# A change to a kernel

A Trainium2 kernel in raw Bass. Each change is traced through the code before it is run; then its result is given, and at the end why.

## The inputs

From the reference program:

~~~python
kernel_name = 'mk_conv_preact_d4_conv_nhwc384_d2d9ba'
~~~

The reference program's inputs, by name, type and shape:

~~~text
x: float32 [8, 8, 11, 384]
L0_conv_knowledge_mask: complex64 [8, 11, 384, 384]
L0_conv_polarization: float32 [8]
L0_conv_gauss_mean: float32 [8]
L0_conv_gauss_std: float32 [8]
L1_conv_knowledge_mask: complex64 [8, 11, 384, 384]
L1_conv_polarization: float32 [8]
L1_conv_gauss_mean: float32 [8]
L1_conv_gauss_std: float32 [8]
L2_conv_knowledge_mask: complex64 [8, 11, 384, 384]
L2_conv_polarization: float32 [8]
L2_conv_gauss_mean: float32 [8]
L2_conv_gauss_std: float32 [8]
L3_conv_knowledge_mask: complex64 [8, 11, 384, 384]
L3_conv_polarization: float32 [8]
L3_conv_gauss_mean: float32 [8]
L3_conv_gauss_std: float32 [8]
~~~

## The kernel

This version passes the check below. Parts that the changes do not touch are left out, as marked.

~~~python
import numpy as np
import concourse.bass as bass
import concourse.mybir as mybir
from contextlib import ExitStack
F32 = mybir.dt.float32
ALU = mybir.AluOpType
ACT = mybir.ActivationFunctionType
AX = mybir.AxisListType
B, N, C, S = 8, 8, 11, 384
LAYERS = 4
P = 128
BI = B * N
HALF = S // 2 + 1
REST = HALF - P
SCH = S // P
G, GE = 32, S // 32
TILES = N * C * LAYERS
RAW = 8
PIECE = 2
PIECES = -(-C // PIECE)
AHEAD = 5
SLOT = 256
TINY = 1e-17
GN_EPS = 1e-5
TWO_PI_HI = 6.28125
TWO_PI_LO = 2 * np.pi - 6.28125
ROUND = 12582912.0
COLS = {}
# ... lines 29 to 33 left out
NCONST = _at
def constants():
    t = np.zeros((P, NCONST), np.float32)
    def put(name, m):
        a = COLS[name][0]
        t[:m.shape[0], a:a + m.shape[1]] = m
    ri, b, i = np.meshgrid(np.arange(2), np.arange(B), np.arange(N), indexing="ij")
    ri, b, i = ri.ravel(), b.ravel(), i.ravel()
# ... lines 42 to 45 left out
    put("rows2", np.tile(np.eye(BI), (1, 2)))
# ... lines 47 to 58 left out
    idft = np.zeros((P, 2, 2, S))
# ... lines 60 to 62 left out
    return (t.astype(f), np.ascontiguousarray(dft.reshape(P, -1)).astype(f),
            np.ascontiguousarray(idft.reshape(P, -1)).astype(f))
def smear_layers(nc, x, masks, pols, means, stds, const_d, dft_d, idft_d, out):
    ctx = ExitStack()
    with ctx:
        def sb(name, *shape):
            return ctx.enter_context(nc.sbuf_tensor(name, list(shape), F32))
        def ps(name, *shape):
            return ctx.enter_context(nc.psum_tensor(name, list(shape), F32))
        def sem(name):
            return ctx.enter_context(nc.semaphore(name))
        raw = sb("raw", P, RAW, SCH, 2 * S)
        squares = sb("squares", P, SCH, 2 * S)
        qsum = sb("qsum", P, SCH, S)
        wT = sb("wT", P, 4, SCH, S)
        expT = sb("expT", P, 2, SCH, S)
        kmax = sb("kmax", P, 4, SCH)
        negk = sb("negk", P, 4, SCH)
        zsum = sb("zsum", P, 4, SCH)
        zinv = sb("zinv", P, SCH)
        En = sb("En", P, 2, 2, SCH, HALF)
        Et = sb("Et", P, 2, 2, SCH, HALF)
        szT = sb("szT", P, 2, SCH, 3 * B)
        szx = sb("szx", P, 2, 3 * BI)
        szrow = sb("szrow", P, 2, HALF)
        prod = sb("prod", P, 2, HALF)
        acc = sb("acc", P, 2, HALF)
        tmrow = sb("tmrow", 2 * B, N, HALF)
        tmall = sb("tmall", P, HALF)
        mixB = sb("mixB", P, P)
        mixrow = sb("mixrow", P, C, N)
        sig = sb("sig", P, SCH + 1, 3 * BI)
        sigY = sb("sigY", P, 2, 3 * BI)
        signext = sb("signext", P, SCH + 1, 3 * BI)
        xT = sb("xT", P, SCH, BI)
        xall = sb("xall", BI, C + 2, S)
        xn = sb("xn", P, S)
        scr = sb("scr", P, PIECE, S)
        gsum = sb("gsum", BI, C, G)
# ... lines 102 to 114 left out
        Yt = sb("Yt", P, 2, P)
# ... lines 116 to 118 left out
        idft = sb("idft", P, 2, 2, S)
# ... lines 120 to 128 left out
        QT = ps("QT", P, SCH, 512)
        PA = ps("PA", P, 1024)
        PB = ps("PB", P, 1024)
        X = ps("X", P, 512)
        def con(name, rows):
            a, n = COLS[name]
            return cst[0:rows, a:a + n]
        ident = con("ident", P)
        SM = X[:, 0:HALF]
        TM = X[0:2 * B, SLOT:SLOT + HALF]
# ... lines 139 to 142 left out
        qsum_ready = sem("qsum_ready")
        qT_ready = sem("qT_ready")
# ... lines 145 to 156 left out
        Et_ready = sem("Et_ready")
        smtm_ready = sem("smtm_ready")
        prod_ready = sem("prod_ready")
        tmrow_ready = sem("tmrow_ready")
        acc_done = sem("acc_done")
        Et_re_ready = sem("Et_re_ready")
# ... lines 163 to 184 left out
        sig_psum = sem("sig_psum")
        signext_ready = sem("signext_ready")
        sig_ready = sem("sig_ready")
        sigY_ready = sem("sigY_ready")
        y_steps = sem("y_steps")
        mixB_ready = sem("mixB_ready")
        tmall_ready = sem("tmall_ready")
        t1_psum = sem("t1_psum")
        ya_psum = sem("ya_psum")
        Yt_ready = sem("Yt_ready")
        y_psum = sem("y_psum")
        x_kept = sem("x_kept")
        pool_gate = sem("pool_gate")
        load_gate = sem("load_gate")
        dve_gate = sem("dve_gate")
        x_final = sem("x_final")
        stored = sem("stored")
        class Tally:
            def __init__(self, per_layer, per_c):
                self.per_layer, self.per_c, self.n, self.base = per_layer, per_c, 0, 0
            def layer(self, l):
                if isinstance(self.base, int):
                    self.start = self.base + self.n
                self.base, self.n = l * (self.per_layer + C * self.per_c) + self.start, 0
            def channel(self, c):
                assert self.n == self.per_layer, (self.n, self.per_layer)
                self.base, self.n = self.base + self.per_layer + c * self.per_c, 0
            def end(self):
                assert self.n == self.per_c, (self.n, self.per_c)
            def next(self):
                self.n += 1
                return self.base + (self.n - 1)
        from_one = (x_kept, szb_ready, y_psum, Et_ready, prod_ready, sig_psum, sig_ready, ya_psum, tmrow_ready,
                    smtm_ready, acc_done, xT_psum, mixB_ready, Yt_ready, t1_psum,
                    x_final, tmall_ready)
        def past(n):
            return n + 1
        def wait(eng, s, value):
            if not isinstance(value, int) or value > 0:
                eng.wait_ge(s, value)
        def prologue(step):
            for g in range(-AHEAD, 0):
                step(0, g)
        block = ctx.enter_context(nc.Block())
        @block.sync
        def _(eng):
            def load(l, n, j, t):
                eng.dma_start(raw[:, j % RAW, :, :],
                              masks[l][j, n].rearrange("(m p) f -> p m f", p=P)).then_inc(raw_loaded[j % RAW], 16)
            for s in from_one:
                eng.sem_inc(s, 1)
            load(0, 0, 0, 0)
            eng.dma_start(cst[:, :], const_d).then_inc(consts_loaded, 16)
            eng.dma_start(xall[:, 1:C + 1, :], x.rearrange("b i c s -> (b i) c s")).then_inc(consts_loaded, 16)
            for j in range(1, 4):
                load(0, 0, j, j)
            for k, par in enumerate((pols, means, stds)):
                for l in range(LAYERS):
                    eng.dma_start(pcol0[:, k, l:l + 1], par[l].rearrange("(i o) -> i o", o=1)).then_inc(consts_loaded, 16)
                    eng.dma_start(prow0[:, k, l, :], par[l].rearrange("(o i) -> o i", o=1)).then_inc(consts_loaded, 16)
            eng.dma_start(dft[:, :, :, :].rearrange("p a b s -> p (a b s)"), dft_d).then_inc(consts_loaded, 16)
            eng.dma_start(idft[:, :, :, :].rearrange("p a b s -> p (a b s)"), idft_d).then_inc(consts_loaded, 16)
            for j in range(4, RAW):
                load(0, 0, j, j)
            def refill(l, n, it):
                for j in range(N):
                    eng.wait_ge(Et_ready, past((it - 1) * N + j + 1))
                    load(l, n, j, 0)
            def gather(it, finishes):
                eng.wait_ge(tmrow_ready, past(it * N))
                eng.sem_inc(load_gate, 1)
                eng.wait_ge(t1_psum, past(finishes))
                for j in range(N):
                    eng.dma_start(tmall[j * 2 * B:(j + 1) * 2 * B, :], tmrow[:, j, :]).then_inc(tmall_ready, 16)
            for l in range(LAYERS):
                if l > 0:
                    refill(l, 0, l * C)
                    gather(l * C, l * C + l - 1)
                with eng.Fori(1, C) as n:
                    it = n + l * C
                    refill(l, n, it)
                    gather(it, it + l)
            for j in range(AHEAD):
                eng.wait_ge(Et_ready, past(TILES - N + j + 1))
                load(0, 0, j, 0)
            gather(LAYERS * C, LAYERS * C + LAYERS - 1)
            eng.wait_ge(x_final, past((C + 1) * LAYERS))
            eng.dma_start(out.rearrange("b i c s -> (b i) c s"), xall[:, 1:C + 1, :]).then_inc(stored, 16)
            eng.wait_ge(stored, 16)
            for j in range(AHEAD):
                eng.wait_ge(raw_loaded[j], 16 * (TILES // RAW + 1))
        N_CONST_LOADS = 4 + 2 * 3 * LAYERS
        @block.scalar
        def _(eng):
# ... lines 279 to 281 left out
            eng.wait_ge(trig_in, 1)
            eng.activation(pcol[:, 3:5, :], ptmp[:, 0:2, 0:LAYERS], ACT.Sin).then_inc(trig_out, 1)
            eng.wait_ge(trig_in, 2)
            eng.activation(prow[:, 3:5, :, :].rearrange("p a l i -> p a (l i)"), ptmp[:, :, :],
                           ACT.Sin).then_inc(trig_out, 1)
            eng.preload_act_table_set("natural_log_exp_and_others")
            def take_squares(t, j):
                eng.wait_ge(raw_loaded[j % RAW], (t - (j % RAW)) * 2 + 16)
                wait(eng, qsum_ready, t)
                eng.activation(squares[:, :, :], raw[:, j % RAW, :, :], ACT.Square).then_inc(squares_ready, 1)
            def inverse_magnitude(t, j):
                eng.wait_ge(qT_ready, t + 1)
                wait(eng, Et_ready, past(t - 3))
                w = wT[:, j % 4, :, :]
                eng.activation(w, QT[:, :, 0:S], ACT.Ln, bias=tiny2[:, 0:1]).then_inc(ln_done, 1)
                eng.wait_ge(ln_done, t + 1)
                eng.activation(w, w, ACT.Exp, scale=-0.5).then_inc(rinv_ready, 1)
            def exponentials(t, j):
                eng.wait_ge(negk_ready, t + 1)
                for k in range(SCH):
                    a = expT[:, j % 2, k, :]
                    e = eng.activation(a, a, ACT.Exp, bias=negk[:, j % 4, k:k + 1], accum_out=zsum[:, j % 4, k:k + 1])
                e.then_inc(exp_ready, 1)
            def rows_of_sz(t, j, c):
                eng.wait_ge(szb_ready, past(t + 1))
                eng.wait_ge(prod_ready, past(t))
                eng.activation(szrow[:, :, :], PA[:, 0:2 * HALF], ACT.Copy,
                               scale=mixcol[:, c, j:j + 1]).then_inc(szrow_ready, 1)
            def step(base, j, c=None):
                t = base + j
                if c is not None:
                    if j == 4:
                        fetch_x(c[1])
                    if j == 5:
                        fetch_sig(c[1], c[2])
                    rows_of_sz(t, j, c[0])
                if j + 2 >= 0:
                    exponentials(t + 2, j + 2)
                if j + 3 >= 0:
                    inverse_magnitude(t + 3, j + 3)
                take_squares(t + 5, j + 5)
            def fetch_x(f):
                eng.wait_ge(xT_psum, past(f + 1))
                eng.wait_ge(sig_psum, past(f))
                eng.activation(xT[:, :, :], PA[:, 0:S].rearrange("p (k r) -> p k r", r=P)[:, :, 0:BI],
                               ACT.Copy).then_inc(xT_ready, 1)
            def fetch_sig(f, copies):
                eng.wait_ge(sig_psum, past(f + 1))
                eng.wait_ge(sig_ready, past(copies))
                view = PB[:, 0:(SCH + 1) * 2 * BI].rearrange("p (a b) -> p a b", a=SCH + 1)
                eng.activation(signext[:, :, BI:3 * BI], view, ACT.Copy)
                eng.activation(signext[:, :, 0:BI], view[:, :, BI:2 * BI], ACT.Copy, scale=-1.0).then_inc(signext_ready, 1)
            prologue(step)
            with eng.Fori(0, LAYERS) as l:
                eng.wait_ge(mean_psum, l + 1)
                eng.activation(mean[:, :], PA[0:BI, 0:G], ACT.Copy).then_inc(mean_ready, 1)
                for k in range(PIECES):
                    n = min(PIECE, C - PIECE * k)
                    eng.wait_ge(centred, PIECES * l + k + 1)
                    eng.activation(scr[0:BI, 0:n, :], scr[0:BI, 0:n, :], ACT.Square).then_inc(centred_sq, 1)
                eng.wait_ge(var_psum, l + 1)
                eng.activation(rstd[:, :], PB[0:BI, 0:G], ACT.Ln, bias=gneps[0:BI, 0:1]).then_inc(act_done, 1)
                eng.wait_ge(act_done, 4 * l + 1)
                eng.activation(rstd[:, :], rstd[:, :], ACT.Exp, scale=-0.5).then_inc(rstd_ready, 1)
# ... lines 346 to 350 left out
                eng.activation(mixrow[:, :, :], mixrow[:, :, :], ACT.Exp, scale=-0.5).then_inc(mix_exp, 1)
                fetch_x(l * (C + 1))
                fetch_sig(l * (C + 1), l * C)
                with eng.Fori(0, C) as c:
                    it = l * C + c
                    for j in range(N):
                        if j == 0:
                            eng.wait_ge(mix_ready, l + 1)
                        step(it * N, j, (c, it + l + 1, it + 1))
        @block.gpsimd
        def _(eng):
            eng.wait_ge(consts_loaded, 16 * N_CONST_LOADS)
            def sum_squares(t):
                eng.wait_ge(squares_ready, t + 1)
                wait(eng, qT_ready, t)
                v = squares[:, :, :].rearrange("p m (t r) -> p m t r", r=2)
                eng.tensor_tensor(qsum[:, :, :], v[:, :, :, 0], v[:, :, :, 1], ALU.add).then_inc(qsum_ready, 1)
            def weights(t, j):
                eng.wait_ge(exp_ready, t + 1)
                w, e = wT[:, j % 4, :, :], expT[:, j % 2, :, :]
                eng.tensor_tensor(w[:, 0:2, :], w[:, 0:2, :], e[:, 0:2, :], ALU.mult)
                eng.tensor_tensor(w[:, 2, 0:HALF], w[:, 2, 0:HALF], e[:, 2, 0:HALF], ALU.mult).then_inc(w_ready, 1)
            def sum_over_j(t, j, f):
                eng.wait_ge(prod_ready, past(t + 1))
                if j == 0:
                    eng.wait_ge(ya_psum, past(f + 1))
                    eng.sem_inc(pool_gate, 1)
                    eng.tensor_copy(acc[:, :, :], prod[:, :, :]).then_inc(acc_done, 1)
                else:
                    eng.wait_ge(acc_done, past(t))
                    eng.tensor_tensor(acc[:, :, :], acc[:, :, :], prod[:, :, :], ALU.add).then_inc(acc_done, 1)
            def step(base, j, f=None):
                t = base + j
                if f is not None and j > 0:
                    sum_over_j(t - 1, j - 1, f)
                if j + 4 >= 0:
                    sum_squares(t + 4)
                if j + 2 >= 0:
                    weights(t + 2, j + 2)
            prologue(step)
            with eng.Fori(0, LAYERS) as l:
                with eng.Fori(0, C) as c:
                    it = l * C + c
                    f = it + l
                    for j in range(N):
                        if j == 2:
                            eng.wait_ge(mix_ready, l + 1)
                            eng.wait_ge(t1_psum, past(f + 1))
                            eng.tensor_tensor(
                                mixB[:, :].rearrange("p (r i) -> p r i", i=N),
                                con("same", P).rearrange("p (r i) -> p r i", i=N),
                                mixrow[:, c, :].unsqueeze(1).to_broadcast([P, 2 * B, N]),
                                ALU.mult).then_inc(mixB_ready, 1)
                        step(it * N, j, f)
                    sum_over_j(it * N + N - 1, N - 1, f)
        @block.tensor
        def _(eng):
            def turn(out, in_):
                k = in_.shape[0]
                return eng.transpose(out, in_, cst[0:k, 0:k])
            eng.wait_ge(consts_loaded, 16 * N_CONST_LOADS)
            eng.matmul(PA[:, 0:3 * LAYERS], con("spread8", N), pcol0[:, :, :], start=True, stop=True)
            eng.matmul(PA[:, 64:64 + 3 * LAYERS * N], con("ones", 1), prow0[:, :, :, :],
                       start=True, stop=True).then_inc(params_ready, 1)
            def rows_of_sz(t):
                eng.wait_ge(szT_ready, t + 1)
                eng.wait_ge(Et_re_ready, t + 1)
                for u in range(2):
                    for k, n in ((0, P), (1, REST)):
                        last = turn(PA[:, u * HALF + k * P:u * HALF + k * P + n], szx[0:n, k, (1 - u) * BI:(3 - u) * BI])
                last.then_inc(szb_ready, 1)
            def transpose_squares(t):
                eng.wait_ge(qsum_ready, t + 1)
                wait(eng, kmax_done, t)
                for k in range(SCH):
                    for m in range(SCH):
                        last = turn(QT[:, k, m * P:(m + 1) * P], qsum[:, m, k * P:(k + 1) * P])
                last.then_inc(qT_ready, 1)
            def transpose_weights(t, j):
                eng.wait_ge(w_ready, t + 1)
                wait(eng, Et_ready, past(t))
                for m in range(SCH):
                    for k, n in ((0, P), (1, REST)):
                        last = turn(PB[:, m * SLOT + k * P:m * SLOT + k * P + n], wT[0:n, j % 4, k, m * P:(m + 1) * P])
                last.then_inc(wN_ready, 1)
            def transpose_raw(t, j, ri):
                if ri == 0:
                    wait(eng, szrow_ready, t)
                else:
                    eng.wait_ge(En_ready, t + 1)
                bank = (PA, PB)[ri]
                v = raw[:, j % RAW, :, :].rearrange("p m (t r) -> p m t r", r=2)
                for k in range(SCH):
                    for m, n in ((0, P), (1, REST)):
                        last = turn(bank[:, k * SLOT + m * P:k * SLOT + m * P + n], v[0:n, m, k * P:(k + 1) * P, ri])
                last.then_inc(rT_ready, 1)
            def products_sm(t, j):
                eng.wait_ge(En_ready, t + 1)
                wait(eng, prod_ready, past(t))
                wait(eng, tmrow_ready, past(t))
                for m in range(SCH):
                    for ri in range(2):
                        eng.matmul(SM, sig[:, m, (1 - ri) * BI:(3 - ri) * BI], En[:, j % 2, ri, m, :],
                                   start=(m == 0 and ri == 0), stop=(m == SCH - 1 and ri == 1))
            def products_tm(t, j):
                eng.wait_ge(Et_ready, past(t + 1))
                for k in range(SCH):
                    for ri in range(2):
                        last = eng.matmul(TM, szT[:, j % 2, k, (1 - ri) * B:(3 - ri) * B], Et[:, j % 2, ri, k, :],
                                          start=(k == 0 and ri == 0), stop=(k == SCH - 1 and ri == 1))
                last.then_inc(smtm_ready, 1)
            def step(base, j, it=None, f=None):
                t = base + j
                if j == 0:
                    transpose_squares(t + 3)
                if it is not None:
                    between(t, j, it, f)
                if it is not None:
                    if j == 0:
                        eng.wait_ge(signext_ready, f + 1)
                        eng.wait_ge(sig_ready, past(it + 1))
                    rows_of_sz(t)
                if j + 1 >= 0:
                    transpose_weights(t + 1, j + 1)
                if it is not None:
                    products_sm(t, j)
                if j + 1 >= 0:
                    transpose_raw(t + 1, j + 1, 0)
                    transpose_raw(t + 1, j + 1, 1)
                if j + 3 >= 0 and j != 0:
                    transpose_squares(t + 3)
                if it is not None:
                    products_tm(t, j)
            def fetch_x(f):
                eng.wait_ge(xn_ready, f + 1)
                for k in range(SCH):
                    last = turn(PA[:, k * P:(k + 1) * P], xn[:, k * P:(k + 1) * P])
                last.then_inc(xT_psum, 1)
            def fetch_sig(f):
                eng.wait_ge(xT_ready, f + 1)
                for m in range(SCH + 1):
                    s0 = m * P if m < SCH else REST
                    for ri in range(2):
                        for k in range(SCH):
                            last = eng.matmul(PB[:, (2 * m + ri) * BI:(2 * m + ri + 1) * BI], dft[:, k, ri, s0:s0 + P],
                                              xT[:, k, :], start=(k == 0), stop=(k == SCH - 1))
                last.then_inc(sig_psum, 1)
            def finish_smears(it):
                eng.wait_ge(mixB_ready, past(it))
                eng.wait_ge(tmall_ready, past(16 * N * it))
                for k, s0 in ((0, 0), (1, REST)):
                    last = eng.matmul(PA[:, k * P:(k + 1) * P], tmall[:, s0:s0 + P], mixB[:, :], start=True, stop=True)
                last.then_inc(t1_psum, 1)
                eng.wait_ge(acc_done, past(it * N))
                for k, s0 in ((0, 0), (1, REST)):
                    for ri in range(2):
                        a = k * P + ri * BI
                        last = eng.matmul(PB[:, a:a + BI], acc[:, ri, s0:s0 + P], con("fold", P)[:, ri * BI:(ri + 1) * BI],
                                          start=True, stop=True)
                last.then_inc(ya_psum, 1)
            def finish_y(f):
                eng.wait_ge(Yt_ready, past(f + 1))
                for k in range(2):
                    for ri in range(2):
                        last = eng.matmul(PA[0:BI, 0:S], Yt[:, k, ri * BI:(ri + 1) * BI], idft[:, k, ri, :],
                                          start=(k == 0 and ri == 0), stop=(k == 1 and ri == 1))
                last.then_inc(y_psum, 1)
            def between(t, j, it, f):
                if j == 1:
                    eng.wait_ge(Et_re_ready, t + 1)
                    eng.wait_ge(Et_ready, past(t + 1))
                    finish_smears(it)
                    eng.wait_ge(Yt_ready, past(f + 1))
                if j == 2:
                    eng.wait_ge(Et_re_ready, t + 1)
                    finish_y(f)
                    eng.wait_ge(x_final, past(f + 1))
                if j == 4:
                    eng.wait_ge(Et_re_ready, t + 1)
                    fetch_x(f + 1)
                    eng.wait_ge(xT_ready, f + 2)
                if j == 5:
                    eng.wait_ge(Et_ready, past(t + 1))
                    fetch_sig(f + 1)
                    eng.wait_ge(signext_ready, f + 2)
            eng.wait_ge(params_read, 1)
            prologue(step)
            with eng.Fori(0, LAYERS) as l:
                eng.wait_ge(gtot_ready, l + 1)
                eng.wait_ge(Et_re_ready, l * C * N + 1)
                eng.wait_ge(x_final, past(l * (C + 1)))
                eng.matmul(PA[0:BI, 0:G], con("groupmean", P), gtot[:, :], start=True, stop=True).then_inc(mean_psum, 1)
                eng.wait_ge(vtot_ready, l + 1)
                eng.wait_ge(Et_ready, past(l * C * N + 1))
                eng.matmul(PB[0:BI, 0:G], con("groupmean", P), gtot[:, :], start=True, stop=True).then_inc(var_psum, 1)
                eng.wait_ge(dchot_ready, l + 1)
                eng.matmul(PA[:, 0:C * N], con("samebatch", BI), dchot[:, :, :], start=True, stop=True)
                eng.matmul(PA[:, 96:96 + C], con("rows2", BI), dc[:, :], start=True, stop=True)
                eng.matmul(PA[:, 128:128 + C * N], con("batchof", BI), dchot[:, :, :], start=True, stop=True)
                eng.matmul(PA[:, 224:224 + C], con("nodeof", BI), dc[:, :], start=True, stop=True).then_inc(nb_psum, 1)
                fetch_x(l * (C + 1))
                fetch_sig(l * (C + 1))
                with eng.Fori(0, C) as c:
                    it = l * C + c
                    for j in range(N):
                        step(it * N, j, it, it + l)
                eng.wait_ge(Et_re_ready, (l + 1) * C * N + 1)
                eng.wait_ge(Et_ready, past((l + 1) * C * N + 1))
                finish_smears((l + 1) * C)
                finish_y(l * (C + 1) + C)
        @block.vector
        def _(eng):
            chain = Tally(per_layer=18, per_c=2 * N + 1)
            def then(ins):
                n = chain.next()
                ins.then_inc(dve_done, 1)
                eng.wait_ge(dve_done, n + 1)
# ... lines 568 to 578 left out
            for k, (src, dst, n, w) in enumerate(((PA[:, 0:3 * LAYERS], pcol[:, 0:3, :], P, LAYERS),
# ... lines 580 to 594 left out
                then(eng.tensor_scalar(turns, turns, -1.0, np.pi / 2, ALU.mult, ALU.add))
                eng.tensor_scalar(turns, turns, 1.0, None, ALU.mult).then_inc(trig_in, 1)
                eng.wait_ge(trig_out, k + 1)
            eng.tensor_copy(zinv[:, 0:1], tiny2[:, :]).then_inc(params_read, 1)
            def magnitudes(t, j):
                eng.wait_ge(rinv_ready, t + 1)
                wait(eng, w_ready, t - 1)
                eng.sem_inc(dve_gate, 1)
                for k in range(SCH):
                    last = eng.tensor_tensor_reduce(expT[:, j % 2, k, :], QT[:, k, 0:S], wT[:, j % 4, k, :], 1.0, 0.0,
                                                    ALU.mult, ALU.max, kmax[:, j % 4, k:k + 1])
                last.then_inc(kmax_done, 1)
                eng.wait_ge(kmax_done, t + 1)
                eng.tensor_scalar(negk[:, j % 4, :], kmax[:, j % 4, :], -1.0, None, ALU.mult).then_inc(negk_ready, 1)
            def scaled_signal(t, j):
                eng.wait_ge(exp_ready, t + 1)
                eng.wait_ge(szb_ready, past(t))
                then(eng.reciprocal(zinv[:, :], zsum[:, j % 4, :]))
                v = sig[:, 0:SCH, :].rearrange("p k (q i) -> p k q i", i=N)[:, :, :, j]
                then(eng.tensor_tensor(szT[:, j % 2, :, :], v, zinv[:, :].unsqueeze(2).to_broadcast([P, SCH, 3 * B]), ALU.mult))
                eng.tensor_copy(szx[:, :, :].rearrange("p k (q i) -> p k q i", i=N),
                                szT[:, j % 2, 0:2, :].unsqueeze(3).to_broadcast([P, 2, 3 * B, N])).then_inc(szT_ready, 1)
            def view(bank):
                return bank[:, 0:SCH * SLOT].rearrange("p (k s) -> p k s", s=SLOT)[:, :, 0:HALF]
            def mask_natural(t, j):
                eng.wait_ge(wN_ready, t + 1)
                wait(eng, smtm_ready, past(t - 1))
                v = raw[:, j % RAW, :, :].rearrange("p m (t r) -> p m t r", r=2)
                eng.scalar_tensor_tensor(En[:, j % 2, 0, :, :], v[:, :, 0:HALF, 0], TINY, view(PB), ALU.add, ALU.mult)
                eng.tensor_tensor(En[:, j % 2, 1, :, :], v[:, :, 0:HALF, 1], view(PB), ALU.mult).then_inc(En_ready, 1)
            def mask_transposed(t, j, ri):
                eng.wait_ge(rT_ready, 2 * t + ri + 1)
                w = wT[:, j % 4, :, 0:HALF]
                if ri == 0:
                    eng.scalar_tensor_tensor(Et[:, j % 2, 0, :, :], view(PA), TINY, w, ALU.add, ALU.mult).then_inc(Et_re_ready, 1)
                else:
                    eng.tensor_tensor(Et[:, j % 2, 1, :, :], view(PB), w, ALU.mult).then_inc(Et_ready, 1)
            def products(t, j):
                eng.wait_ge(smtm_ready, past(t + 1))
                eng.wait_ge(szrow_ready, t + 1)
                wait(eng, acc_done, past(t))
                eng.tensor_tensor(prod[:, :, :], szrow[:, :, :], SM.unsqueeze(1).to_broadcast([P, 2, HALF]),
                                  ALU.mult).then_inc(prod_ready, 1)
                if j == 0:
                    eng.wait_ge(tmall_ready, past(16 * t))
                    eng.sem_inc(dve_gate, 1)
                eng.tensor_copy(tmrow[:, j, :], TM).then_inc(tmrow_ready, 1)
            def finish_smears(f):
                eng.wait_ge(t1_psum, past(f + 1))
                t1 = PA[:, 0:2 * P].rearrange("p (k q) -> p k q", k=2)
                for ri in range(2):
                    eng.tensor_tensor(Yt[:, :, ri * BI:(ri + 1) * BI], t1[:, :, ri * BI:(ri + 1) * BI],
                                      sigY[:, :, BI:2 * BI], ALU.mult)
                eng.tensor_tensor(Ytmp[:, :, 0:BI], t1[:, :, BI:2 * BI], sigY[:, :, 0:BI], ALU.mult)
                eng.tensor_tensor(Ytmp[:, :, BI:2 * BI], t1[:, :, 0:BI], sigY[:, :, 2 * BI:3 * BI],
                                  ALU.mult).then_inc(y_steps, 1)
                eng.wait_ge(y_steps, 2 * f + 1)
                eng.tensor_tensor(Yt[:, :, :], Yt[:, :, :], Ytmp[:, :, :], ALU.add).then_inc(y_steps, 1)
                eng.wait_ge(y_steps, 2 * f + 2)
                eng.wait_ge(ya_psum, past(f + 1))
                eng.tensor_tensor(Yt[:, :, :], Yt[:, :, :], PB[:, 0:2 * P].rearrange("p (k q) -> p k q", k=2),
                                  ALU.add).then_inc(Yt_ready, 1)
            def finish_x(f, row):
                eng.wait_ge(y_psum, past(f + 1))
                eng.wait_ge(x_kept, past(f))
                eng.tensor_tensor(xall[:, row, :], xall[:, row, :], PA[0:BI, 0:S], ALU.add).then_inc(x_final, 1)
            def keep_signal(f):
                eng.wait_ge(Yt_ready, past(f))
                eng.sem_inc(dve_gate, 1)
                eng.tensor_copy(sigY[:, :, :], sig[:, 0:SCH + 1:SCH, :]).then_inc(sigY_ready, 1)
            def step(base, j, it=None, f=None, row=None):
                t = base + j
                if it is not None:
                    if j > 0:
                        products(t - 1, j - 1)
                    if j == 0:
                        scaled_signal(t, j)
                if j + 2 >= 0:
                    magnitudes(t + 2, j + 2)
                if it is not None:
                    if j == 1:
                        finish_smears(f)
                    if j == 2:
                        finish_x(f, row)
                if j + 1 >= 0:
                    mask_natural(t + 1, j + 1)
                    mask_transposed(t + 1, j + 1, 0)
                    mask_transposed(t + 1, j + 1, 1)
                if it is not None and j < N - 1:
                    scaled_signal(t + 1, j + 1)
            def fetch(f, c):
                wait(eng, xT_psum, past(f))
                def gv(a):
                    return a.rearrange("p (g e) -> p g e", e=GE)
                def gb(a):
                    return a.unsqueeze(2).to_broadcast([BI, G, GE])
                then(eng.tensor_tensor(gv(xn[0:BI, :]), gv(xall[:, c + 1, :]), gb(mean[:, :]), ALU.subtract))
                eng.tensor_tensor(gv(xn[0:BI, :]), gv(xn[0:BI, :]), gb(rstd[:, :]), ALU.mult).then_inc(xn_ready, 1)
                eng.wait_ge(xn_ready, f + 1)
                eng.scalar_tensor_tensor(xall[:, c + 1, :], xn[0:BI, :], keep[:, :].unsqueeze(2)[:, c, :], xall[:, c + 1, :],
                                         ALU.mult, ALU.add).then_inc(x_kept, 1)
            eng.wait_ge(consts_loaded, 16 * N_CONST_LOADS)
            prologue(step)
            with eng.Fori(0, LAYERS) as l:
                chain.layer(l)
                xg = xall[:, 1:C + 1, :].rearrange("p c (g e) -> p c g e", e=GE)
                then(eng.tensor_reduce(gsum[:, :, :], xg, AX.X, ALU.add))
                eng.tensor_reduce(gtot[0:BI, :], gsum[:, :, :].rearrange("p c g -> p g c"), AX.X, ALU.add).then_inc(gtot_ready, 1)
                eng.wait_ge(mean_ready, l + 1)
                for k in range(PIECES):
# ... lines 705 to 710 left out
                    then(eng.tensor_reduce(vpart[:, k, :], v.rearrange("p c g e -> p g c e"), AX.XY, ALU.add))
                eng.tensor_reduce(gtot[0:BI, :], vpart[:, :, :].rearrange("p k g -> p g k"), AX.X, ALU.add).then_inc(vtot_ready, 1)
                eng.wait_ge(rstd_ready, l + 1)
                then(eng.scalar_tensor_tensor(gtmp[:, :, :], mean[:, :].unsqueeze(1).to_broadcast([BI, C, G]), -float(GE),
# ... lines 715 to 730 left out
                eng.tensor_scalar(mixcol[:, :, :], mixcol[:, :, :], lcol[:, 1:2], None, ALU.mult)
                wait(eng, mixB_ready, past(l * C))
                mr = mixrow[:, :, :]
                then(eng.tensor_tensor(mr, nbj, xj[:, :].unsqueeze(2).to_broadcast([P, C, N]), ALU.mult))
                def row(k):
                    return lrow[:, k, :].unsqueeze(1).to_broadcast([P, C, N])
                then(eng.scalar_tensor_tensor(mr, mr, 1.0 / S, row(0), ALU.mult, ALU.subtract))
                eng.tensor_tensor(mr, mr, row(1), ALU.mult).then_inc(corr_ready, 1)
                eng.wait_ge(act_done, 4 * l + 4)
                eng.wait_ge(mix_exp, l + 1)
                then(eng.tensor_reduce(keep[:, 0:C], mixcol[0:BI, :, :], AX.X, ALU.add))
                eng.tensor_scalar(keep[:, 0:C], keep[:, 0:C], -1.0 / N, 1.0, ALU.mult, ALU.add)
                eng.tensor_scalar(mixcol[:, :, :], mixcol[:, :, :], lcol[:, 2:3], None, ALU.mult)
                eng.tensor_tensor(mr, mr, row(2), ALU.mult).then_inc(mix_ready, 1)
                eng.wait_ge(mix_ready, l + 1)
                fetch(l * (C + 1), 0)
                with eng.Fori(0, C) as c:
# ... lines 748 to 751 left out
                    eng.wait_ge(sigY_ready, f + 1)
                    eng.wait_ge(signext_ready, f + 1)
                    eng.tensor_copy(sig[:, :, :], signext[:, :, :]).then_inc(sig_ready, 1)
                    eng.wait_ge(sig_ready, past(it + 1))
# ... lines 756 to 765 left out
                finish_x(f, C)
                eng.wait_ge(x_final, past(f + 1))
_PARAMS = ("knowledge_mask", "polarization", "gauss_mean", "gauss_std")
def kernel(**inputs):
# ... lines 770 to 773 left out
    def give(name, a):
        arrays[name] = np.ascontiguousarray(a)
        return nc.dram_tensor(name, arrays[name].shape, F32, kind="ExternalInput").ap()
# ... lines 777 to 785 left out
    out = nc.dram_tensor("out", (B, N, C, S), F32, kind="ExternalOutput").ap()
# ... lines 787 to 790 left out
~~~

## The check

Each version is built for the chip and then run in the instruction-level simulator with its race detector on. The run must end, and the outputs must be finite and agree with the reference within bounds. A version can fail by a data race, a semaphore race, a deadlock, NaN or inf, wrong values, a read of memory that it has not written, or a refusal by the build. The simulator fills memory that was never written with NaN and refuses most reads of bytes that still belong to an earlier tile.

## Change 1, to the kernel above

~~~diff
--- before.py
+++ after.py
@@ -73,7 +73,7 @@
             return ctx.enter_context(nc.semaphore(name))
         raw = sb("raw", P, RAW, SCH, 2 * S)
         squares = sb("squares", P, SCH, 2 * S)
-        qsum = sb("qsum", P, SCH, S)
+        qsum = sb("qsum", P, 2, SCH, S)
         wT = sb("wT", P, 4, SCH, S)
         expT = sb("expT", P, 2, SCH, S)
         kmax = sb("kmax", P, 4, SCH)
@@ -87,7 +87,7 @@
         szrow = sb("szrow", P, 2, HALF)
         prod = sb("prod", P, 2, HALF)
         acc = sb("acc", P, 2, HALF)
-        tmrow = sb("tmrow", 2 * B, N, HALF)
+        tmrow = sb("tmrow", 2 * B, 2, HALF)
         tmall = sb("tmall", P, HALF)
         mixB = sb("mixB", P, P)
         mixrow = sb("mixrow", P, C, N)
@@ -188,7 +188,7 @@
         sigY_ready = sem("sigY_ready")
         y_steps = sem("y_steps")
         mixB_ready = sem("mixB_ready")
-        tmall_ready = sem("tmall_ready")
+        tm_gathered = [sem(f"tm_gathered{k}") for k in range(2)]
         t1_psum = sem("t1_psum")
         ya_psum = sem("ya_psum")
         Yt_ready = sem("Yt_ready")
@@ -216,7 +216,7 @@
                 return self.base + (self.n - 1)
         from_one = (x_kept, szb_ready, y_psum, Et_ready, prod_ready, sig_psum, sig_ready, ya_psum, tmrow_ready,
                     smtm_ready, acc_done, xT_psum, mixB_ready, Yt_ready, t1_psum,
-                    x_final, tmall_ready)
+                    x_final, *tm_gathered)
         def past(n):
             return n + 1
         def wait(eng, s, value):
@@ -246,28 +246,28 @@
             eng.dma_start(idft[:, :, :, :].rearrange("p a b s -> p (a b s)"), idft_d).then_inc(consts_loaded, 16)
             for j in range(4, RAW):
                 load(0, 0, j, j)
-            def refill(l, n, it):
+            def gather(it, j, finishes):
+                eng.wait_ge(tmrow_ready, past((it - 1) * N + j + 1))
+                if j == 0:
+                    eng.sem_inc(load_gate, 1)
+                    eng.wait_ge(t1_psum, past(finishes))
+                eng.dma_start(tmall[j * 2 * B:(j + 1) * 2 * B, :], tmrow[:, j % 2, :]).then_inc(tm_gathered[j % 2], 16)
+            def refill(l, n, it, finishes):
                 for j in range(N):
                     eng.wait_ge(Et_ready, past((it - 1) * N + j + 1))
                     load(l, n, j, 0)
-            def gather(it, finishes):
-                eng.wait_ge(tmrow_ready, past(it * N))
-                eng.sem_inc(load_gate, 1)
-                eng.wait_ge(t1_psum, past(finishes))
-                for j in range(N):
-                    eng.dma_start(tmall[j * 2 * B:(j + 1) * 2 * B, :], tmrow[:, j, :]).then_inc(tmall_ready, 16)
+                    gather(it, j, finishes)
             for l in range(LAYERS):
                 if l > 0:
-                    refill(l, 0, l * C)
-                    gather(l * C, l * C + l - 1)
+                    refill(l, 0, l * C, l * C + l - 1)
                 with eng.Fori(1, C) as n:
                     it = n + l * C
-                    refill(l, n, it)
-                    gather(it, it + l)
+                    refill(l, n, it, it + l)
             for j in range(AHEAD):
                 eng.wait_ge(Et_ready, past(TILES - N + j + 1))
                 load(0, 0, j, 0)
-            gather(LAYERS * C, LAYERS * C + LAYERS - 1)
+            for j in range(N):
+                gather(LAYERS * C, j, LAYERS * C + LAYERS - 1)
             eng.wait_ge(x_final, past((C + 1) * LAYERS))
             eng.dma_start(out.rearrange("b i c s -> (b i) c s"), xall[:, 1:C + 1, :]).then_inc(stored, 16)
             eng.wait_ge(stored, 16)
@@ -323,7 +323,7 @@
             def fetch_x(f):
                 eng.wait_ge(xT_psum, past(f + 1))
                 eng.wait_ge(sig_psum, past(f))
-                eng.activation(xT[:, :, :], PA[:, 0:S].rearrange("p (k r) -> p k r", r=P)[:, :, 0:BI],
+                eng.activation(xT[:, :, :], PB[:, 0:S].rearrange("p (k r) -> p k r", r=P)[:, :, 0:BI],
                                ACT.Copy).then_inc(xT_ready, 1)
             def fetch_sig(f, copies):
                 eng.wait_ge(sig_psum, past(f + 1))
@@ -360,11 +360,11 @@
         @block.gpsimd
         def _(eng):
             eng.wait_ge(consts_loaded, 16 * N_CONST_LOADS)
-            def sum_squares(t):
+            def sum_squares(t, j):
                 eng.wait_ge(squares_ready, t + 1)
-                wait(eng, qT_ready, t)
+                wait(eng, qT_ready, t - 1)
                 v = squares[:, :, :].rearrange("p m (t r) -> p m t r", r=2)
-                eng.tensor_tensor(qsum[:, :, :], v[:, :, :, 0], v[:, :, :, 1], ALU.add).then_inc(qsum_ready, 1)
+                eng.tensor_tensor(qsum[:, j % 2, :, :], v[:, :, :, 0], v[:, :, :, 1], ALU.add).then_inc(qsum_ready, 1)
             def weights(t, j):
                 eng.wait_ge(exp_ready, t + 1)
                 w, e = wT[:, j % 4, :, :], expT[:, j % 2, :, :]
@@ -384,7 +384,7 @@
                 if f is not None and j > 0:
                     sum_over_j(t - 1, j - 1, f)
                 if j + 4 >= 0:
-                    sum_squares(t + 4)
+                    sum_squares(t + 4, j + 4)
                 if j + 2 >= 0:
                     weights(t + 2, j + 2)
             prologue(step)
@@ -419,12 +419,12 @@
                     for k, n in ((0, P), (1, REST)):
                         last = turn(PA[:, u * HALF + k * P:u * HALF + k * P + n], szx[0:n, k, (1 - u) * BI:(3 - u) * BI])
                 last.then_inc(szb_ready, 1)
-            def transpose_squares(t):
+            def transpose_squares(t, j):
                 eng.wait_ge(qsum_ready, t + 1)
                 wait(eng, kmax_done, t)
                 for k in range(SCH):
                     for m in range(SCH):
-                        last = turn(QT[:, k, m * P:(m + 1) * P], qsum[:, m, k * P:(k + 1) * P])
+                        last = turn(QT[:, k, m * P:(m + 1) * P], qsum[:, j % 2, m, k * P:(k + 1) * P])
                 last.then_inc(qT_ready, 1)
             def transpose_weights(t, j):
                 eng.wait_ge(w_ready, t + 1)
@@ -461,30 +461,27 @@
                 last.then_inc(smtm_ready, 1)
             def step(base, j, it=None, f=None):
                 t = base + j
-                if j == 0:
-                    transpose_squares(t + 3)
                 if it is not None:
                     between(t, j, it, f)
                 if it is not None:
                     if j == 0:
-                        eng.wait_ge(signext_ready, f + 1)
                         eng.wait_ge(sig_ready, past(it + 1))
                     rows_of_sz(t)
+                    products_sm(t, j)
+                    before_weights(j, it, f)
                 if j + 1 >= 0:
                     transpose_weights(t + 1, j + 1)
-                if it is not None:
-                    products_sm(t, j)
+                    transpose_raw(t + 1, j + 1, 0)
+                if j + 3 >= 0:
+                    transpose_squares(t + 3, j + 3)
                 if j + 1 >= 0:
-                    transpose_raw(t + 1, j + 1, 0)
                     transpose_raw(t + 1, j + 1, 1)
-                if j + 3 >= 0 and j != 0:
-                    transpose_squares(t + 3)
                 if it is not None:
                     products_tm(t, j)
             def fetch_x(f):
                 eng.wait_ge(xn_ready, f + 1)
                 for k in range(SCH):
-                    last = turn(PA[:, k * P:(k + 1) * P], xn[:, k * P:(k + 1) * P])
+                    last = turn(PB[:, k * P:(k + 1) * P], xn[:, k * P:(k + 1) * P])
                 last.then_inc(xT_psum, 1)
             def fetch_sig(f):
                 eng.wait_ge(xT_ready, f + 1)
@@ -497,14 +494,15 @@
                 last.then_inc(sig_psum, 1)
             def finish_smears(it):
                 eng.wait_ge(mixB_ready, past(it))
-                eng.wait_ge(tmall_ready, past(16 * N * it))
+                for slot in tm_gathered:
+                    eng.wait_ge(slot, past(8 * N * it))
                 for k, s0 in ((0, 0), (1, REST)):
-                    last = eng.matmul(PA[:, k * P:(k + 1) * P], tmall[:, s0:s0 + P], mixB[:, :], start=True, stop=True)
+                    last = eng.matmul(PB[:, k * P:(k + 1) * P], tmall[:, s0:s0 + P], mixB[:, :], start=True, stop=True)
                 last.then_inc(t1_psum, 1)
                 eng.wait_ge(acc_done, past(it * N))
                 for k, s0 in ((0, 0), (1, REST)):
                     for ri in range(2):
-                        a = k * P + ri * BI
+                        a = 512 + k * P + ri * BI
                         last = eng.matmul(PB[:, a:a + BI], acc[:, ri, s0:s0 + P], con("fold", P)[:, ri * BI:(ri + 1) * BI],
                                           start=True, stop=True)
                 last.then_inc(ya_psum, 1)
@@ -512,26 +510,30 @@
                 eng.wait_ge(Yt_ready, past(f + 1))
                 for k in range(2):
                     for ri in range(2):
-                        last = eng.matmul(PA[0:BI, 0:S], Yt[:, k, ri * BI:(ri + 1) * BI], idft[:, k, ri, :],
+                        last = eng.matmul(PB[0:BI, 0:S], Yt[:, k, ri * BI:(ri + 1) * BI], idft[:, k, ri, :],
                                           start=(k == 0 and ri == 0), stop=(k == 1 and ri == 1))
                 last.then_inc(y_psum, 1)
             def between(t, j, it, f):
+                if j in (1, 2, 4, 5):
+                    eng.wait_ge(Et_ready, past(t + 1))
                 if j == 1:
-                    eng.wait_ge(Et_re_ready, t + 1)
-                    eng.wait_ge(Et_ready, past(t + 1))
                     finish_smears(it)
+                if j == 2:
+                    finish_y(f)
+                if j == 4:
+                    fetch_x(f + 1)
+                if j == 5:
+                    fetch_sig(f + 1)
+            def before_weights(j, it, f):
+                if j == 0:
+                    eng.wait_ge(signext_ready, f + 1)
+                if j == 1:
                     eng.wait_ge(Yt_ready, past(f + 1))
                 if j == 2:
-                    eng.wait_ge(Et_re_ready, t + 1)
-                    finish_y(f)
                     eng.wait_ge(x_final, past(f + 1))
                 if j == 4:
-                    eng.wait_ge(Et_re_ready, t + 1)
-                    fetch_x(f + 1)
                     eng.wait_ge(xT_ready, f + 2)
                 if j == 5:
-                    eng.wait_ge(Et_ready, past(t + 1))
-                    fetch_sig(f + 1)
                     eng.wait_ge(signext_ready, f + 2)
             eng.wait_ge(params_read, 1)
             prologue(step)
@@ -635,13 +637,12 @@
                 wait(eng, acc_done, past(t))
                 eng.tensor_tensor(prod[:, :, :], szrow[:, :, :], SM.unsqueeze(1).to_broadcast([P, 2, HALF]),
                                   ALU.mult).then_inc(prod_ready, 1)
-                if j == 0:
-                    eng.wait_ge(tmall_ready, past(16 * t))
-                    eng.sem_inc(dve_gate, 1)
-                eng.tensor_copy(tmrow[:, j, :], TM).then_inc(tmrow_ready, 1)
+                eng.wait_ge(tm_gathered[j % 2], past(8 * (t - j % 2)))
+                eng.sem_inc(dve_gate, 1)
+                eng.tensor_copy(tmrow[:, j % 2, :], TM).then_inc(tmrow_ready, 1)
             def finish_smears(f):
                 eng.wait_ge(t1_psum, past(f + 1))
-                t1 = PA[:, 0:2 * P].rearrange("p (k q) -> p k q", k=2)
+                t1 = PB[:, 0:2 * P].rearrange("p (k q) -> p k q", k=2)
                 for ri in range(2):
                     eng.tensor_tensor(Yt[:, :, ri * BI:(ri + 1) * BI], t1[:, :, ri * BI:(ri + 1) * BI],
                                       sigY[:, :, BI:2 * BI], ALU.mult)
@@ -652,12 +653,12 @@
                 eng.tensor_tensor(Yt[:, :, :], Yt[:, :, :], Ytmp[:, :, :], ALU.add).then_inc(y_steps, 1)
                 eng.wait_ge(y_steps, 2 * f + 2)
                 eng.wait_ge(ya_psum, past(f + 1))
-                eng.tensor_tensor(Yt[:, :, :], Yt[:, :, :], PB[:, 0:2 * P].rearrange("p (k q) -> p k q", k=2),
+                eng.tensor_tensor(Yt[:, :, :], Yt[:, :, :], PB[:, 512:512 + 2 * P].rearrange("p (k q) -> p k q", k=2),
                                   ALU.add).then_inc(Yt_ready, 1)
             def finish_x(f, row):
                 eng.wait_ge(y_psum, past(f + 1))
                 eng.wait_ge(x_kept, past(f))
-                eng.tensor_tensor(xall[:, row, :], xall[:, row, :], PA[0:BI, 0:S], ALU.add).then_inc(x_final, 1)
+                eng.tensor_tensor(xall[:, row, :], xall[:, row, :], PB[0:BI, 0:S], ALU.add).then_inc(x_final, 1)
             def keep_signal(f):
                 eng.wait_ge(Yt_ready, past(f))
                 eng.sem_inc(dve_gate, 1)
@@ -669,13 +670,12 @@
                         products(t - 1, j - 1)
                     if j == 0:
                         scaled_signal(t, j)
-                if j + 2 >= 0:
-                    magnitudes(t + 2, j + 2)
-                if it is not None:
                     if j == 1:
                         finish_smears(f)
                     if j == 2:
                         finish_x(f, row)
+                if j + 2 >= 0:
+                    magnitudes(t + 2, j + 2)
                 if j + 1 >= 0:
                     mask_natural(t + 1, j + 1)
                     mask_transposed(t + 1, j + 1, 0)
~~~

### Trace

1. The hunks, in order:
- `qsum` becomes `[P,2,SCH,S]`, `tmrow` becomes `[2B,2,HALF]`.
- `tmall_ready` becomes two semaphores `tm_gathered[0..1]`, both in `from_one`.
- Sync: `gather` is per tile inside `refill`; the tail runs five loads, then eight gathers.
- ACT `fetch_x` reads PB instead of PA.
- Pool `sum_squares` uses slot `j % 2` and waits `qT_ready, t - 1`.
- PE: `transpose_squares` reads the slot and sits between the two raw transposes; `products_sm` moves before `transpose_weights`; `fetch_x`, `finish_smears` and `finish_y` write PB, with `acc` sums at column 512; waits move to `before_weights`.
- DVE: `products` waits a slot semaphore for every tile and writes `tmrow[:, j % 2]`; reads move to PB; `magnitudes` follows the finish calls.

2. Space. `qsum` grows 3·384·4 = 4608 B. `tmrow` shrinks by 6·193·4 = 4632 B. The net is 24 B less per partition, so space closes.

3. Are the `qsum` slots safe? Tile t writes slot t%2 after `qT_ready` reaches t-1, meaning tiles 0..t-2 are transposed. The slot's last user is t-2. Bases are multiples of 8, so j and t have equal parity; in the prologue g=-4 gives tile 0, slot 0. For t=0 and t=1 no wait is needed. `squares` is still protected by ACT's `wait(eng, qsum_ready, t)`. Closed.

4. Does the moved `transpose_squares` make a cycle? At PE step t it needs `kmax_done >= t+3`, which is `magnitudes(t+2)` in DVE step t, ahead of `mask_natural(t+1)`. That needs `rinv_ready` t+3, from ACT step t-1, from `qT_ready` t+3, made in PE step t-1. `qsum_ready` t+4 comes from Pool step t-1. At t=0 the prologue's last step gives `qT_ready` 3, enough for `magnitudes(2)`. No cycle here.

5. PB reuse. `finish_smears` writes PB 0:256 (bank 0) and 512:768 (bank 1) after `Et_ready, past(t + 1)`, the end of the last masked read of PB. `before_weights` holds `transpose_weights` at j=1 for `Yt_ready`, at j=2 for `x_final`, at j=4 for `xT_ready`, at j=5 for `signext_ready`. Between j=1 and j=2 the next `Et_ready` comes after all those reads. `t1` and `ya` are in separate banks, so DVE reading `t1` while PE writes `ya` does not meet the bank collision that the Trainium skill's PSUM page describes. At layer start the `rstd` read of PB precedes `rstd_ready`, hence `xn_ready`, hence `fetch_x`. All match their readers.

6. `products_sm` earlier. It writes X after `prod_ready` and `tmrow_ready` past(t), so both reads of X for tile t-1 are over. `En_ready` t+1 was produced in the preceding step. The order SM then TM is kept, and SM is complete before TM's `start` clears bits in that bank.

7. Semaphore arithmetic of the gathers. Tile t waits `tm_gathered[j % 2] >= 1 + 8*(t - j%2)`. Before t, the slot was used (t - j%2)/2 times at 16 each, the same number. For t=0 and 1 the bound is 1, met by the initial increment; for t=2 it is 17, requiring gather 0; for t=3 it is 17 on slot 1. `finish_smears(it)` needs 1+64·it on both, four gathers of 16 per channel. Only one DMA per slot semaphore is in flight, because DVE waits for gather t-2 before producing row t. The full count therefore means landed data, as the Trainium skill's DMA page requires.

8. Can the steady-state sync order stall DVE? In `refill` the order is wait Et(j), load j, gather j. DVE step j runs `products(j-1)`, which needs gather j-3; that sits after Et(j-3), already produced at DVE step j-4. Gather 0 also needs `t1_psum`, made by PE at j=1 before DVE step 3. For it=1: gather 0 waits t1_psum >= 2, the first `finish_smears`, reached at PE step 1. A middle channel behaves the same. The layer crossing uses `l*C + l - 1`, which counts finishes through the last channel. This order runs.

9. The tail differs. TILES = 8·11·4 = 352. The last channel holds tiles 344..351, and its gathers come only from `gather(LAYERS * C, j, ...)`, since the last `refill(3, 10, 43, 46)` gathers 336..343. Before them on the sync queue stands `for j in range(AHEAD): eng.wait_ge(Et_ready, past(TILES - N + j + 1))`, with j up to 4: bound past(349) = 350, i.e. Et for tiles 0..348 finished. So no gather of tile 344 can issue before Et of tile 348.

10. What does DVE need before Et of tile 348? Step j=3 of the last channel has t=347. Its order is `products(346, 2)`, `scaled_signal` later, `magnitudes(349)`, `mask_natural(348)`, `mask_transposed(348, ., 1)`. The first of them reaches `eng.wait_ge(tm_gathered[0], past(8 * (346 - 0)))` = 2769.

11. What can slot 0 hold then? Gathers through tile 343 give 1 + 16·172 = 2753. The missing 16 is the gather of tile 344. Could another queue provide it? Only sync issues gathers. Is Et 348 made elsewhere? `Et_ready` is incremented by `mask_transposed` with ri=1, on DVE, after `products(346)` in the same in-order queue; the initial increment is already inside past().

12. State at the stop: `Et_ready` stands at 349 (tiles 0..347 plus the initial 1), sync waits for 350, DVE waits for 2769 with 2753 present. The sync waits for j=0..3 need 346..349 and pass; j=4 does not. Formerly, on DVE, only j==0 waited on the gather of a whole earlier channel, so the load order at the tail was harmless; now the per-tile wait closes the cycle.

13. Other places briefly. `tmall` written per tile waits at j=0 for `t1_psum`, so the earlier read of `tmall` is over. `finishes` = 47 at the tail equals finishes through channel 43. The initial contents of `tmall` and the last `products` call per channel are in left-out lines; neither affects the cycle in steps 9 to 12.

14. Weighing. No race, wrong slot or unfilled read was found earlier in the run. The cycle in the last channel holds on every schedule, since it rests on two in-order queues and exact counts. The forecast is that execution stops with sync and DVE waiting on each other.

Verdict before the run: it deadlocks (chance of passing: 3 in 100).

### Result

The version deadlocked.

~~~text
DeadlockException: Deadlock detected!
simulate(): machine quiescent with 37 timeline(s) still parked — deadlock:
  core 0 I-1061: parked on SemWait { wait: SyncWait { sync_type: semaphore, id: 117, ant_name: Some("exp_ready"), wait_mode: sem_ge_reg, wait_value: None, wait_reg: Some("Pool_tmp_1020") }, receive_overhead_ns: 35 }
  core 0 I-1463: parked on SemWait { wait: SyncWait { sync_type: semaphore, id: 128, ant_name: Some("tmrow_ready"), wait_mode: sem_ge_reg, wait_value: None, wait_reg: Some("PE_tmp_1284") }, receive_overhead_ns: 29 }
  core 0 I-2261: parked on SemWait { wait: SyncWait { sync_type: semaphore, id: 159, ant_name: Some("tm_gathered0"), wait_mode: sem_ge_reg, wait_value: None, wait_reg: Some("DVE_tmp_2258") }, receive_overhead_ns: 11 }
[cut]
~~~

## Trying a fix

Steps 9 to 12 found it. The message parks DVE on `tm_gathered0`, the wait those steps put at 2769 against 2753, and PE on `tmrow_ready`. Its values are register-held and sync's line is cut. Each tail gather has to issue before the next load's `Et_ready` wait.

~~~diff
--- before.py
+++ after.py
@@ -264,8 +264,8 @@
                     it = n + l * C
                     refill(l, n, it, it + l)
-            for j in range(AHEAD):
-                eng.wait_ge(Et_ready, past(TILES - N + j + 1))
-                load(0, 0, j, 0)
             for j in range(N):
+                if j < AHEAD:
+                    eng.wait_ge(Et_ready, past(TILES - N + j + 1))
+                    load(0, 0, j, 0)
                 gather(LAYERS * C, j, LAYERS * C + LAYERS - 1)
             eng.wait_ge(x_final, past((C + 1) * LAYERS))
~~~

Gather 344 now follows `Et_ready` for tile 344 only, so slot 0 reaches 2769 before `products(346)` needs it, and sync then waits for tile 348. The tail still issues five loads and eight gathers, so final counts and space are unchanged. Loads 1 to 4 now wait behind earlier gathers, as in `refill`. The remaining risk is a fault hidden after this stop or one resting on left-out lines; the moved PB accesses appear ordered. Chance of passing: 90 in 100.

The patched version passed the check.

The run confirms that the reordered tail ends the deadlock, and the check found no second fault behind it; it ran in the simulator, not on a chip. The patch cures the fault and keeps the two slots. It gives up issuing tail loads 1 to 4 ahead of the gathers.

"Each tail gather has to issue" is too wide: gather 344 alone must precede the `j` = 4 wait. "Follows `Et_ready` for tile 344 only" omits gather 344's `tmrow_ready` and `t1_psum` waits. "Before `products(346)` needs it" is not ensured: DVE may still wait there, but the wait can now be met.

## Why change 1 failed

The passing kernel had the same tail loads, but on DVE only `j == 0` waited for gathers, and those were of earlier channels. A queue that drains a two-slot ring must not wait, ahead of a drain, for work that the producer does only after that drain. The rule comes from the code's counts, plus the strict FIFO of VectorE that the Trainium skill's PSUM page gives. A chip would hang too by the same waits (not run).

The trace in hindsight. Steps 9 to 12 decided it, and their counts hold when recounted. The patched version, changed only in the tail, supports the slot arithmetic of step 7 and the steady-state order of step 8 in the simulator. Step 13 left `tmall`'s initial contents and the last `products` call of a channel to left-out lines; neither enters the cycle. The trace named no second fault, and the run showed none.

To carry over. When a buffer filled once per channel becomes a two-slot ring with a wait on every tile, trace the epilogue of the queue that drains it: an older loop of loads placed before the final drains may wait for tiles that the producer can make only after those drains.
